# A change to a kernel

A Trainium2 kernel in raw Bass. Each change is traced through the code before it is run; then its result is given, and at the end why.

## The inputs

From the reference program:

~~~python
kernel_name = 'mk_flamingo_gated_d1_seqx_r4_5d6da5'
~~~

The reference program's inputs, by name, type and shape:

~~~text
x: float32 [4, 1024, 256]
ctx_1024: float32 [4, 154, 256]
g_xattn: float32 [1]
g_ffn: float32 [1]
L0_xattn_Wk: float32 [256, 256]
L0_xattn_Wv: float32 [256, 256]
L0_xattn_Wq: float32 [256, 256]
L0_xattn_Wo: float32 [256, 256]
L0_xattn_p_params: float32 [16, 9]
L0_ffn_gate_w: float32 [8, 256]
L0_ffn_correction_bias: float32 [8]
L0_ffn_Wg: float32 [8, 256, 128]
L0_ffn_Wu: float32 [8, 256, 128]
L0_ffn_Wd: float32 [8, 128, 256]
L0_ffn_Wg_s: float32 [256, 128]
L0_ffn_Wu_s: float32 [256, 128]
L0_ffn_Wd_s: float32 [128, 256]
~~~

## The kernel

This version passes the check below. Parts that the changes do not touch are left out, as marked.

~~~python
from contextlib import ExitStack
import concourse.bass as bass
import numpy as np
from concourse import mybir
F32 = mybir.dt.float32
F32R = mybir.dt.float32r
ALU = mybir.AluOpType
ACT = mybir.ActivationFunctionType
AX_X = mybir.AxisListType.X
P = 128
B, S, D = 4, 1024, 256
KL = 154
KPAD = 160
H, HD = 16, 16
DIST = 4
KM = P - DIST
K1 = KL - KM
E, I = 8, 128
NT = S // P
C = D // P
HALF = 512
NSTK = H // 2
PAIR = 2 * KL
NG = H // 4
# ... lines 25 to 29 left out
ROW = 64
KQ = 3 * HD
KS = KQ + 2
# ... lines 33 to 41 left out
def constants():
# ... lines 43 to 61 left out
    for name, n in (("lower4", 4), ("lower8", E)):
        a, b = np.divmod(np.arange(n * n)[None], n)
# ... lines 64 to 66 left out
def attention(nc, outer, ctx, x1, tg, t):
    def sb(name, shape, dt=F32, where=ctx):
        return where.enter_context(nc.sbuf_tensor(name, shape, dt))
    def sem(name):
        return outer.enter_context(nc.semaphore(name))
# ... lines 72 to 81 stand in the diff
    vb = sb("vb", [P, NG, 4, 32], where=outer)
    ex = sb("ex", [P, NEX, HALF], where=outer)
    raw = sb("raw", [P, NG, HALF], where=outer)
    dent = sb("dent", [P, H * HALF // P], where=outer)
    at = sb("at", [P, 2, HALF], where=outer)
# ... lines 87 to 89 left out
    xth, xtl = sb("xth", [P, C, HALF], F32R), sb("xtl", [P, C, HALF], F32R)
    qh, ql = sb("qh", [P, C, HALF], F32R), sb("ql", [P, C, HALF], F32R)
    kp = sb("kp", [P, C, KL])
    kh, kl = sb("kh", [P, C, KL], F32R), sb("kl", [P, C, KL], F32R)
    q_buf = {i: sb(f"qs{i}", [P, NSTK, HALF], F32R) for i in (0, 2)}
    d0 = [sb(f"d0{part}", [P, H, P], F32R) for part in ("h", "l")]
    d0s = [sb(f"d0s{part}", [P, H, 32], F32R) for part in ("h", "l")]
    d1 = [sb(f"d1{part}", [P, H, 32], F32R) for part in ("h", "l")]
# ... lines 98 to 108 left out
    idr = sb("idr", [P, P], F32R)
# ... lines 110 to 112 left out
    q_buf[1] = sb("qs1", [P, NSTK, HALF], F32R)
    k_buf = [sb(f"ks{i}", [P, NSTK, KL], F32R) for i in range(2)]
    k2 = sb("k2", [P, NSTK, P], F32R)
    vs = sb("vs", [P, D + 64])
    mx, nm = sb("mx", [P, TU, H]), sb("nm", [P, TU, 2 * H])
    mt = sb("mt", [2 * H, HALF], F32R)
    raw_first = sb("raw_first", [P, NG, HALF])
    raws = (raw_first, raw)
    wq = raw[:, 0, :].rearrange("p (c d) -> p c d", c=C)
    q_d = nc.dram_tensor("q_d", (NU, 2, P, C * HALF), F32).ap()
    k_d = nc.dram_tensor("k_d", (B, 2, P, C * KL), F32).ap()
# ... lines 124 to 134 stand in the diff
    xT_ps, xT_hi, work_free = sem("xT_ps"), sem("xT_hi"), sem("work_free")
    k_ps, kh_s, kl_s, v_ps = sem("k_ps"), sem("k_hi"), sem("k_lo"), sem("v_ps")
    q_ps, q_hi = sem("q_ps"), sem("q_hi")
    qd_out, kd_out = sem("q_stored"), sem("k_stored")
    qs_in, ks_in, ms_in = sem("qs_in"), sem("ks_in"), sem("ms_in")
    k2_s, v_s = sem("k2"), sem("v")
    sm_ps, mx_s = sem("scores_ps"), sem("mx")
    r_ps, relc_s, d_s = sem("rel_ps"), sem("relc"), sem("d")
    nmh_s, nm_s, mT_ps, mT_s = sem("nm_hi"), sem("nm"), sem("mT_ps"), sem("mT")
    st_ps, exp_s, pva_ps, pv_ps, raw_s = sem("sT_ps"), sem("exp"), sem("pva_ps"), sem("pv_ps"), sem("raw")
# ... lines 145 to 162 stand in the diff
        if u > 0:
            work_uses += [("y", u - 1, 0), ("y", u - 1, 1)]
    work_uses += [("y", NU - 1, 0), ("y", NU - 1, 1)]
    USE = {use: i for i, use in enumerate(work_uses)}
    def bank(*use):
        return W[USE[use] % 2]
    def freed(*use):
        return USE[use] + 1
# ... lines 171 to 173 left out
    def kept(u):
        return raws[u % 2]
    def qs(u):
        return q_buf[u % RQ]
# ... lines 178 to 184 stand in the diff
        eng.wait_ge(raw_s, NG * NU)
    def residual_done(eng):
        eng.wait_ge(work_free, len(work_uses))
    def sync(sp, load_weights):
        for dst, src in ((cst[:], t["cst"][:, 0:NKEPT]), (raw[:, 1, 0:P], t["cst"][:, NKEPT:NKEPT + P])):
            sp.dma_start(dst, src).then_inc(w_in, 16)
        sp.dma_start(x1[:, 0:TU, :], t["x"][0][:, 0:TU, :]).then_inc(x_first, 16)
        for dst, src in ((raw[:, 0, :], t["wq"].rearrange("p c d -> p (c d)")), (rel[:], t["rel"]), (gates[:], t["gates"])):
            sp.dma_start(dst, src).then_inc(w_in, 16)
        sp.dma_start(ctxb[:], t["ctx"][0]).then_inc(c_in, 16)
        sp.dma_start(wk[:], t["wk"]).then_inc(wk_in, 16)
        sp.dma_start(x1[:, TU:NT, :], t["x"][0][:, TU:NT, :]).then_inc(x_in[0], 16)
        sp.dma_start(wv[:], t["wv"]).then_inc(kv_in, 16)
        sp.dma_start(wo[:], t["wo"]).then_inc(kv_in, 16)
        def q_store(u, part):
            sp.dma_start(q_d[u, part], (qh, ql)[part][:].rearrange("p c n -> p (c n)").bitcast(F32)).then_inc(qd_out, 16)
# ... lines 201 to 239 stand in the diff
        def reciprocals_in(u):
# ... lines 241 to 304 stand in the diff
        def rstd_of(u):
            pool.wait_ge(mv_s, TU * (u + 1))
            nc.gpsimd.tensor_tensor(veps[:], mv[:, :, 1], con("eps"), ALU.add).then_inc(veps_s, 1)
            pool.wait_ge(veps_s, u + 1)
            if u > 0:
# ... lines 310 to 316 stand in the diff
        def values(b):
            pool.wait_ge(work_free, freed("v", b))
            if b > 0:
                pool.wait_ge(pv_ps, NG * 2 * b)
            nc.gpsimd.tensor_copy(va[:, :, 0:HD], vs[:, 0:D].rearrange("p (h d) -> p h d", h=H)).then_inc(v_s, 1)
            strip = con("strip").unsqueeze(1).unsqueeze(3).broadcast_to([P, NG, 4, HD])
            nc.gpsimd.tensor_tensor(vb[:, :, :, 0:HD], strip,
                                    vs[:, D:D + 64].rearrange("p (g d) -> p g d", g=NG).unsqueeze(2)
                                    .broadcast_to([P, NG, 4, HD]), ALU.mult).then_inc(v_s, 1)
        def rotated(b):
            n = 5 * b
            pool.wait_ge(relc_s, b + 1)
            shape = [P, 2 * H, 4, DIST]
            rot = con("rot").rearrange("p (r d) -> p r d", r=4).unsqueeze(1).broadcast_to(shape)
            nc.gpsimd.tensor_tensor(rotc[:], relc[:].unsqueeze(2).broadcast_to(shape), rot, ALU.mult).then_inc(rel_step, 1)
            pool.wait_ge(rel_step, n + 1)
            nc.gpsimd.tensor_tensor(rotc[:, :, :, 0:2], rotc[:, :, :, 0:2], rotc[:, :, :, 2:4], ALU.add).then_inc(rel_step, 1)
            pool.wait_ge(rel_step, n + 2)
            nc.gpsimd.tensor_tensor(relr[:], rotc[:, :, :, 0], rotc[:, :, :, 1], ALU.add).then_inc(rel_step, 1)
            pool.wait_ge(rel_step, n + 3)
            nc.gpsimd.tensor_copy(relr_h[:], relr[:]).then_inc(rel_step, 1)
            pool.wait_ge(rel_step, n + 4)
# ... lines 339 to 345 stand in the diff
                    part[:, tile * H:(tile + 1) * H, :].unsqueeze(2).broadcast_to([P, H, width // 4, 4]),
                    con(band).rearrange("p (a r) -> p a r", r=4).unsqueeze(1).broadcast_to([P, H, width // 4, 4]),
                    ALU.mult).then_inc(d_s, 1)
            def masked(out, causal, width):
                nc.gpsimd.tensor_tensor(out[:], out[:], con(causal).unsqueeze(1).broadcast_to([P, H, width]),
                                        ALU.add).then_inc(d_s, 1)
            pool.wait_ge(rel_step, 5 * b + 5)
            banded(d1[0], relr_h, 1, "band1", 32)
            pool.wait_ge(d_s, NDS * b + 1)
            masked(d1[0], "causal1", 32)
            banded(d1[1], relr_l, 1, "band1", 32)
            banded(d0[0], relr_h, 0, "band0", P)
            pool.wait_ge(d_s, NDS * b + 4)
            masked(d0[0], "causal0", P)
            banded(d0[1], relr_l, 0, "band0", P)
            pool.wait_ge(d_s, NDS * b + 6)
            for part in range(2):
                nc.gpsimd.tensor_copy(d0s[part][:, :, 0:DIST], d0[part][:, :, KM:P]).then_inc(d_s, 1)
        def unit(u):
            b = u // 2
            ahead = u < NU - 2
            if u % 2 == 0 and u > 0:
# ... lines 368 to 381 stand in the diff
        rstd_of(2)
        for u in range(NU):
            unit(u)
        return lambda: divide(NU - 2), lambda: divide(NU - 1)
    def scalar(act):
        act.wait_ge(w_in, 5 * 16)
        nc.scalar.activation(tg[:], gates[:], ACT.Tanh).then_inc(g_set, 1)
        nc.scalar.copy(idr[:], raw[:, 1, 0:P]).then_inc(const_set, 1)
# ... lines 390 to 393 left out
        def k_hi(b):
            act.wait_ge(work_free, freed("k", b))
            if b > 0:
                act.wait_ge(kd_out, 32 * b)
            nc.scalar.copy(kh[:], kp[:]).then_inc(kh_s, 1)
# ... lines 399 to 403 left out
                    act.wait_ge(r_ps, u // 2 + 1)
            nc.scalar.copy(qh[:, m, :], bank("q", u, m)[:]).then_inc(q_hi, 1)
        def short_chunk(b, a):
# ... lines 407 to 419 stand in the diff
                act.wait_ge(at_s, 2 * (u - 1))
            nc.scalar.copy(kept(u)[:, g, :], OT[:]).then_inc(raw_s, 1)
        def exponential(u, i):
            group = NG * u + i // 5
            n = NI * u + i
            short = i % 5 == 4
            if short and group > 0:
# ... lines 427 to 436 stand in the diff
                exponential(u, i)
                if i in (0, 1) and u % 2 == 0 and u > 0:
                    short_chunk(u // 2, i)
# ... lines 440 to 443 left out
                if ahead and i in X_HI:
                    x_hi(u + 2, X_HI.index(i))
                if ahead and i == K_HI and u % 2 == 0:
# ... lines 447 to 463 stand in the diff
    def vector(dve):
        dve.wait_ge(pool_set, 2)
        nc.vector.memset(va[:, :, HD:HD + 1], 1.0)
# ... lines 467 to 479 stand in the diff
            if u > 0:
                dve.wait_ge(veps_s, u)
                dve.wait_ge(xn_s, TU * u)
            for i in range(TU):
                nc.vector.bn_aggr(mv[:, i, :], stats[:, i, :]).then_inc(mv_s, 1)
        def normalised(u):
            dve.wait_ge(rstd_s, u + 1)
            if u > 0:
                dve.wait_ge(xT_ps, 2 * u)
            for i in range(TU):
                nc.vector.tensor_scalar(xn[:, i, :], x1[:, TU * u + i, :], mv[:, i, 0:1], rstd[:, i:i + 1],
                                        ALU.subtract, ALU.mult).then_inc(xn_s, 1)
        def x_lo(u, c):
            dve.wait_ge(xT_hi, 2 * u + c + 1)
            nc.vector.tensor_tensor(xtl[:, c, :], bank("x", u, c)[:], xth[:, c, :], ALU.subtract).then_inc(work_free, 1)
        def q_lo(u, m):
# ... lines 496 to 498 left out
            nc.vector.tensor_tensor(ql[:, m, :], bank("q", u, m)[:], qh[:, m, :], ALU.subtract).then_inc(work_free, 1)
        def k_in(b):
            dve.wait_ge(k_ps, b + 1)
            if b > 0:
                dve.wait_ge(kl_s, b)
            nc.vector.tensor_scalar(kp[:], bank("k", b)[:, 0:C * KL].rearrange("p (c k) -> p c k", c=C),
                                    rel[:, 2 * DIST:], None, ALU.add).then_inc(work_free, 1)
        def k_lo(b):
            dve.wait_ge(kh_s, b + 1)
            if b > 0:
                dve.wait_ge(kd_out, 32 * b)
            nc.vector.tensor_tensor(kl[:], kp[:], kh[:], ALU.subtract).then_inc(kl_s, 1)
        def rel_out(b):
            dve.wait_ge(r_ps, b + 1)
            if b > 0:
                dve.wait_ge(rel_step, 5 * (b - 1) + 1)
            for tile in range(2):
                done = nc.vector.tensor_copy(
                    relc[:, tile * H:(tile + 1) * H, :].rearrange("p (s a) d -> p a s d", a=2),
                    bank("r", b)[:, tile * ROW:(tile + 1) * ROW].rearrange("p (a s d) -> p a s d", a=2, s=NSTK))
                if tile == 1:
                    done.then_inc(relc_s, 1)
            dve.wait_ge(relc_s, b + 1)
            nc.vector.nop().then_inc(work_free, 1)
        def v_in(b):
            dve.wait_ge(v_ps, b + 1)
            if b > 0:
                dve.wait_ge(v_s, 2 * b)
            nc.vector.tensor_copy(vs[:], bank("v", b)[:, 0:D + 64]).then_inc(work_free, 1)
        def maximum(u, f):
# ... lines 529 to 553 stand in the diff
        def reciprocals(u):
            dve.wait_ge(den_in, 16 * (u + 1))
            nc.vector.reciprocal(dent[:], dent[:]).then_inc(rden_s, 1)
        def residual(u, pr):
            dve.wait_ge(y_ps, 2 * u + pr + 1)
            tile = TU * u + 2 * pr
            xs = x1[:, tile:tile + 2, :]
            nc.vector.scalar_tensor_tensor(xs, bank("y", u, pr)[:].rearrange("p (t d) -> p t d", t=2), tg[:, 0:1], xs,
                                           ALU.mult, ALU.add).then_inc(work_free, 1)
        def unit(u):
            ahead = u < NU - 2
# ... lines 565 to 578 stand in the diff
                    reciprocals(u - 1)
                if i == RV_OUT and ahead:
                    if u % 2:
                        v_in(u // 2 + 1)
                    else:
                        rel_out(u // 2 + 1)
                if u < NU - 3 and i in STATS:
                    tile_stats(u + 3, (2 * STATS.index(i), 2 * STATS.index(i) + 1))
                    if i == STATS[1]:
                        norm_stats(u + 3)
# ... lines 589 to 594 left out
        dve.wait_ge(x_first, 16)
# ... lines 596 to 599 left out
        nc.vector.scalar_tensor_tensor(wql[:], wq, SCALE, wqh[:], ALU.mult, ALU.subtract).then_inc(wq_set, 1)
        normalised(0)
# ... lines 602 to 604 left out
        nc.vector.tensor_tensor(relm[:], reld[:].unsqueeze(1).broadcast_to([P, 8, DIST]),
                                con("block").unsqueeze(2).broadcast_to([P, 8, DIST]), ALU.mult).then_inc(rel_set, 1)
        dve.wait_ge(rel_set, 2)
        nc.vector.tensor_copy(relh[:], relm[:]).then_inc(rel_set, 1)
        dve.wait_ge(rel_set, 3)
# ... lines 610 to 637 stand in the diff
        def residuals(u):
            for pr in range(2):
                residual(u, pr)
        return lambda: reciprocals(NU - 1), lambda: residuals(NU - 2), lambda: residuals(NU - 1)
    def tensor(pe):
        pe.wait_ge(const_set, 1)
        pe.wait_ge(wq_set, 2)
        ident = idr[:].bitcast(F32)
        def work(*use):
            if USE[use] > 1:
                pe.wait_ge(work_free, USE[use] - 1)
            return bank(*use)
        def transposes(u, c):
            w = work("x", u, c)
            pe.wait_ge(xn_s, TU * (u + 1))
            for j in range(TU):
                last_one = nc.tensor.transpose(w[:, j * P:(j + 1) * P], xn[:, j, c * P:(c + 1) * P], ident)
            last_one.then_inc(xT_ps, 1)
        def keys(b):
            pe.wait_ge(c_in, 16 * (b + 1))
            w = work("k", b)
            for m in range(2):
                for c in range(C):
                    last_one = nc.tensor.matmul(w[:, m * KL:(m + 1) * KL], wk[:, c, m * P:(m + 1) * P], ctxb[:, c, 0:KL],
                                                start=(c == 0), stop=(c == C - 1))
            last_one.then_inc(k_ps, 1)
        def values_in(b):
# ... lines 665 to 668 left out
            for j in range(4):
                for c in range(C):
                    last_one = nc.tensor.matmul(w[32 * j:32 * j + 32, D:D + 64], ctxb[:, c, KM:KM + 32],
                                                wv[:, c, :].rearrange("p (g j d) -> p g j d", g=NG, j=4)[:, :, j, :],
                                                start=(c == 0), stop=(c == C - 1))
            last_one.then_inc(v_ps, 1)
        def queries(u, m, pieces=range(C)):
            for c in pieces:
                if c == 0:
                    pe.wait_ge(work_free, freed("x", u, 1))
                    work("q", u, m)
                w = bank("q", u, m)
                for k, (wa, xa) in enumerate(((wql, xth), (wqh, xtl), (wqh, xth))):
                    last_one = nc.tensor.matmul(w[:], wa[:, c, m * P:(m + 1) * P], xa[:, c, :],
                                                start=(c == 0 and k == 0), stop=(c == C - 1 and k == 2))
                if c == C - 1:
                    last_one.then_inc(q_ps, 1)
        def relative(b):
            u = 2 * b
            pe.wait_ge(work_free, freed("q", u, 1))
            w = work("r", b)
            for tile in range(2):
                for m in range(2):
                    for k, (qa, ra) in enumerate(((ql, relh), (qh, rell), (qh, relh))):
                        col = tile * ROW + m * 8 * DIST
                        last_one = nc.tensor.matmul(w[:, col:col + 8 * DIST], qa[:, m, tile * P:(tile + 1) * P],
                                                    ra[:].rearrange("p s d -> p (s d)"), start=(k == 0), stop=(k == 2))
            last_one.then_inc(r_ps, 1)
        def fill(u, f):
            h, b = u % 2, u // 2
            tile, sp = fill_of(h, f)
# ... lines 700 to 728 stand in the diff
            for j in range(TU):
                last_one = nc.tensor.transpose(w[0:32, j * P:(j + 1) * P], nm[:, j, :], ident)
            last_one.then_inc(mT_ps, 1)
        def added(out, keys, q, corrections):
            for part in corrections:
# ... lines 734 to 762 stand in the diff
                                            start=(k == 0), stop=(k == 1))
            if h == 0:
                heads = slice(4 * g, 4 * g + 4)
                added(out, P, slice(KM, P), [part[:, heads, :] for part in d0s])
                last_one = added(out, P, slice(P, 2 * P), [part[:, heads, :] for part in d1])
            last_one.then_inc(st_ps, 1)
        def values(u, g, short):
            n = NI * u + 5 * g
            pe.wait_ge(exp_s, n + 4 + short)
            if not short:
                if u > 0 or g > 0:
# ... lines 774 to 780 stand in the diff
                last_one.then_inc(pva_ps, 1)
            else:
                q0 = KM if u % 2 == 0 else 0
                nc.tensor.matmul(OT[:, q0:HALF], vb[:, g, :, :].rearrange("p j d -> p (j d)"),
                                 ex[:, (n + 4) % NEX, q0:HALF], start=False, stop=True, skip_group_check=True)\
                    .then_inc(pv_ps, 1)
        def project(u, pr):
            pe.wait_ge(at_s, 2 * (u + 1))
            if u == 0 and pr == 0:
                pe.wait_ge(kv_in, 2 * 16)
            w = work("y", u, pr)
            for k in range(2):
                j = 2 * pr + k
                for g in range(2):
                    last_one = nc.tensor.matmul(w[:, k * D:(k + 1) * D], at[:, g, j * P:(j + 1) * P], wo[:, g, :],
                                                start=(g == 0), stop=(g == 1))
            last_one.then_inc(y_ps, 1)
        def unit(u):
# ... lines 799 to 818 stand in the diff
                    if u % 2:
                        values_in(b + 1)
                    else:
                        relative(b + 1)
                if i == NFILL + 1 and u < NU - 1:
                    max_T(u + 1)
                if i in (18, 19) and 0 < u < NU - 1:
# ... lines 826 to 835 stand in the diff
            transposes(1, c)
        pe.wait_ge(kv_in, 2 * 16)
        values_in(0)
        for m in range(2):
            queries(1, m)
        for f in range(NFILL):
            fill(0, f)
# ... lines 843 to 852 left out
def experts(nc, ctx, x1, tg, t, out, attend):
    (attend_sync, attend_gpsimd, attend_scalar, attend_vector, attend_tensor, scores_done, exp_done, raw_done,
     residual_done) = attend
    def sb(name, shape, dt=F32):
        return ctx.enter_context(nc.sbuf_tensor(name, shape, dt))
    def sem(name):
        return ctx.enter_context(nc.semaphore(name))
# ... lines 860 to 877 left out
    rows = sb("rows", [32 + E, HALF])
# ... lines 879 to 891 left out
    R = 3
    sg = sb("sg", [P, R, HALF])
    hh, hl = sb("hh", [P, R, HALF], F32R), sb("hl", [P, R, HALF], F32R)
    def bank(name):
        return ctx.enter_context(nc.psum_tensor(name, [P, HALF], F32))
# ... lines 897 to 899 left out
    PU = [bank("pu0"), bank("pu1")]
    w_in, c_in = [sem(f"wx_in{e}") for e in range(NE1)], sem("const_in")
    w_hi, w_lo, gst_s, tab_s = sem("wx_hi"), sem("wx_lo"), sem("router_set"), sem("tables_set")
    stat_s, mv_s, veps_s, rstd_s, xn_s = sem("stat_b"), sem("mv_b"), sem("veps_b"), sem("rstd_b"), sem("xn_b")
    t_ps, t_hi, misc_free = sem("xT_ps_b"), sem("xT_hi_b"), sem("misc_free")
    gl_ps, lgT_s, lg_ps, sc_s = sem("router_ps"), sem("router_out"), sem("logits_ps"), sem("scores_set")
# ... lines 906 to 909 left out
    waited = sem("waited_b")
# ... lines 911 to 913 left out
    RG = 2
# ... lines 915 to 954 left out
    def _(pool):
# ... lines 956 to 960 left out
        def rstd_of(n):
            pool.wait_ge(mv_s, TB * (n + 1))
            nc.gpsimd.tensor_tensor(veps[:], mv[:, :, 1], con("eps"), ALU.add).then_inc(veps_s, 1)
            pool.wait_ge(veps_s, n + 1)
            nc.gpsimd.tensor_tensor(rstd[:], veps[:], con("mhalf"), ALU.pow).then_inc(rstd_s, 1)
# ... lines 966 to 1028 left out
    def _(dve):
# ... lines 1030 to 1041 left out
        def norm_stats(n):
            for i in range(TB):
                nc.vector.bn_stats(stats[:, i, :], x1[:, n * TB + i, :]).then_inc(stat_s, 1)
            dve.wait_ge(stat_s, TB * (n + 1))
            dve.nop().then_inc(waited, 1)
            for i in range(TB):
                nc.vector.bn_aggr(mv[:, i, :], stats[:, i, :]).then_inc(mv_s, 1)
        def normalised(n):
            dve.wait_ge(rstd_s, n + 1)
            dve.wait_ge(t_ps, 2 * n)
            for i in range(TB):
                nc.vector.tensor_scalar(xn[:, i, :], x1[:, n * TB + i, :], mv[:, i, 0:1], rstd[:, i:i + 1],
                                        ALU.subtract, ALU.mult).then_inc(xn_s, 1)
        def x_lo(n, slot, chunks=range(C)):
            for c in chunks:
                dve.wait_ge(t_hi, 2 * n + c + 1)
                nc.vector.tensor_tensor(xl[:, slot, c, :], PM[:], xh[:, slot, c, :], ALU.subtract).then_inc(misc_free, 1)
# ... lines 1059 to 1062 left out
        def routing(n, part):
            at = [0 if part == 0 else 8]
# ... lines 1065 to 1106 left out
        def product(k, i):
# ... lines 1108 to 1110 left out
            done = nc.vector.tensor_tensor(sg[:, i % R, :], PU[i % RG][:], sg[:, i % R, :], ALU.mult)
# ... lines 1112 to 1169 left out
    def _(pe):
# ... lines 1171 to 1178 left out
        def transposes(n, chunks=range(C)):
            for c in chunks:
                pe.wait_ge(misc_free, 4 * n + c + 1)
                if c == 0:
                    pe.wait_ge(xn_s, TB * (n + 1))
                for j in range(TB):
                    last = nc.tensor.transpose(PM[:, j * P:(j + 1) * P], xn[:, j, c * P:(c + 1) * P], ident)
                last.then_inc(t_ps, 1)
# ... lines 1187 to 1219 left out
        def down(k, i):
# ... lines 1221 to 1225 left out
            for j in range(TB):
                q = slice(j * P, (j + 1) * P)
                y = PY[j // 2][:, (j % 2) * D:(j % 2 + 1) * D]
                for s, (ha, wa) in enumerate(split3((hh, hl), (wxh, wxl))):
                    last = nc.tensor.matmul(y, ha[:, i % R, q], wa[:, e, 2 * C * I:XW],
                                            start=(e == 0 and s == 0 and j % 2 == 0), stop=(e == NE1 - 1 and s == 2),
                                            skip_group_check=True)
# ... lines 1233 to 1261 left out
def program(nc, t, out):
    with ExitStack() as outer:
        x1 = outer.enter_context(nc.sbuf_tensor("x1", [P, B * NT, D], F32))
# ... lines 1265 to 1268 left out
def kernel(x, ctx_1024, g_xattn, g_ffn, L0_xattn_Wk, L0_xattn_Wv, L0_xattn_Wq, L0_xattn_Wo, L0_xattn_p_params,
# ... lines 1270 to 1273 left out
    def rows(w):
# ... lines 1275 to 1282 left out
    for at, many, one in ((0, L0_ffn_Wg, L0_ffn_Wg_s), (C * I, L0_ffn_Wu, L0_ffn_Wu_s)):
# ... lines 1284 to 1310 left out
~~~

## The check

Each version is built for the chip and then run in the instruction-level simulator with its race detector on. The run must end, and the outputs must be finite and agree with the reference within bounds. A version can fail by a data race, a semaphore race, a deadlock, NaN or inf, wrong values, a read of memory that it has not written, or a refusal by the build. The simulator fills memory that was never written with NaN and refuses most reads of bytes that still belong to an earlier tile.

## Change 1, to the kernel above

~~~diff
--- before.py
+++ after.py
@@ -72,10 +72,10 @@
     TU = NT // 2
     NU = 2 * B
     NI = 20
-    NEV = 3 * NG
     NFILL = TU * NSTK // 2
     NEX = 9
     RQ = 3
+    RM = 3
     gates = sb("gates", [P, 2], where=outer)
     wo = sb("wo", [P, 2, D], where=outer)
     va = sb("va", [P, H, 32], where=outer)
@@ -124,11 +124,11 @@
     den_d = nc.dram_tensor("den_d", (4, NG * HALF), F32).ap()
     rden_d = nc.dram_tensor("rden_d", (4, NG * HALF), F32).ap()
     W = [ctx.enter_context(nc.psum_tensor(f"work{i}", [P, HALF], F32)) for i in range(2)]
-    SM = ctx.enter_context(nc.psum_tensor("smax", [P, 2, HALF], F32))
-    ST = ctx.enter_context(nc.psum_tensor("sT", [P, 3, HALF], F32))
+    SM = ctx.enter_context(nc.psum_tensor("smax", [P, 3, HALF], F32))
+    ST = ctx.enter_context(nc.psum_tensor("sT", [P, 2, HALF], F32))
     OT = ctx.enter_context(nc.psum_tensor("oT", [P, HALF], F32))
     x_in, w_in, c_in = [sem(f"x_in{i}") for i in range(B)], sem("w_in"), sem("ctx_in")
-    wk_in, kv_in, x_first, fill_in = sem("wk_in"), sem("wv_wo_in"), sem("x_first_half_in"), sem("fill_in")
+    wk_in, kv_in, x_first, zero_s = sem("wk_in"), sem("wv_wo_in"), sem("x_first_half_in"), sem("q_zeroed")
     const_set, pool_set, wq_set, rel_set = sem("const_set"), sem("pool_set"), sem("wq_set"), sem("rel_set")
     rel_step, g_set = sem("rel_step"), sem("g_set")
     stat_s, mv_s, veps_s, rstd_s, xn_s = sem("stat"), sem("mv"), sem("veps"), sem("rstd"), sem("xn")
@@ -145,18 +145,20 @@
     shift_in, den_out, den_in, rden_s, rden_out, rden_in = sem("shift_in"), sem("den_out"), sem("den_in"), sem("rden"), sem("rden_out"), sem("rden_in")
     at_s, y_ps = sem("at"), sem("y_ps")
     NDS = 8
-    XN_AT, X_PE, X_HI, X_LO = 0, (1, 2), (2, 3), (3, 4)
-    K_PE, K_IN, K_HI, K_LO = 0, 1, 2, 3
+    XN_AT, X_PE, X_HI, X_LO = 15, 1, (1, 2), (2, 3)
+    K_PE, K_IN, K_HI, K_LO = 2, 3, 4, 5
     Q_PE, Q_HI, Q_LO = (4, 5, 6, 7), (6, 8), (7, 9)
-    RV_PE, RV_OUT, RECIP, STATS = 10, 11, 9, (13, 14)
-    work_uses = [("x", 0, 0), ("x", 0, 1), ("q", 0, 0), ("q", 0, 1), ("k", 0), ("r", 0), ("x", 1, 0), ("x", 1, 1),
+    RV_PE, RV_OUT, RECIP, STATS = 11, 12, 10, (12, 13)
+    work_uses = [("x", 0, 0), ("x", 0, 1), ("k", 0), ("q", 0, 0), ("q", 0, 1), ("r", 0), ("x", 1, 0), ("x", 1, 1),
                  ("v", 0), ("q", 1, 0), ("q", 1, 1), ("m", 0)]
     for u in range(NU):
         ahead = u < NU - 2
+        if ahead:
+            work_uses += [("x", u + 2, 0), ("x", u + 2, 1)]
         if ahead and u % 2 == 0:
             work_uses.append(("k", u // 2 + 1))
         if ahead:
-            work_uses += [("x", u + 2, 0), ("x", u + 2, 1), ("q", u + 2, 0), ("q", u + 2, 1)]
+            work_uses += [("q", u + 2, 0), ("q", u + 2, 1)]
             work_uses.append(("v", u // 2 + 1) if u % 2 else ("r", u // 2 + 1))
         if u < NU - 1:
             work_uses.append(("m", u + 1))
@@ -178,7 +180,7 @@
     def ks(b):
         return k_buf[b % 2]
     def scores_done(eng):
-        eng.wait_ge(st_ps, NEV * NU)
+        eng.wait_ge(st_ps, NI * NU)
     def exp_done(eng):
         eng.wait_ge(exp_s, NI * NU)
     def raw_done(eng):
@@ -201,39 +203,36 @@
         def q_stack(u):
             sp.wait_ge(qd_out, 32 * (u + 1))
             if u > 2:
-                sp.wait_ge(st_ps, NEV * (u - 2))
+                sp.wait_ge(st_ps, NI * (u - 2))
+            elif u > 0:
+                sp.wait_ge(zero_s, u)
             for r in range(3):
                 rows = q_d[u, r % 2].rearrange("(s d) (a n) -> a d s n", d=HD, a=2)
                 for a in range(2):
                     at_row = ROW * a + HD * r
                     sp.dma_start(qs(u)[at_row:at_row + HD, :, :].bitcast(F32), rows[a]).then_inc(qs_in, 16)
-        def k_stack(b):
+        def k_store(b):
             sp.wait_ge(kh_s, b + 1)
             sp.dma_start(k_d[b, 0], kh[:].rearrange("p c k -> p (c k)").bitcast(F32)).then_inc(kd_out, 16)
             sp.wait_ge(kl_s, b + 1)
             sp.dma_start(k_d[b, 1], kl[:].rearrange("p c k -> p (c k)").bitcast(F32)).then_inc(kd_out, 16)
+        def k_stack(b):
             sp.wait_ge(kd_out, 32 * (b + 1))
             if b > 1:
-                sp.wait_ge(st_ps, NEV * 2 * (b - 1))
+                sp.wait_ge(st_ps, NI * 2 * (b - 1))
             for r in range(3):
                 rows = k_d[b, r // 2].rearrange("(s d) (a k) -> a d s k", d=HD, a=2)
                 for a in range(2):
                     at_row = ROW * a + HD * r
                     sp.dma_start(ks(b)[at_row:at_row + HD, :, :].bitcast(F32), rows[a]).then_inc(ks_in, 16)
-        def m_stack(u):
-            sp.wait_ge(mT_s, u + 1)
-            for a in range(2):
-                for part in range(2):
-                    at_row = ROW * a + KQ + part
-                    sp.dma_start(qs(u)[at_row:at_row + 1, :, :].bitcast(F32),
-                                 mt[H * part + a:H * (part + 1):2, :].bitcast(F32)).then_inc(ms_in, 16)
         def divisors_out(u):
             sp.wait_ge(raw_s, NG * (u + 1))
             sp.dma_start(den_d.rearrange("j (g n) -> j g n", g=NG), kept(u)[HD::32, :, :]).then_inc(den_out, 16)
+            for j in range(4):
+                sp.dma_start(kept(u)[32 * j + HD:32 * j + 32, 0:2, :], kept(u)[32 * j:32 * j + HD, 2:4, :]).then_inc(shift_in, 16)
+        def divisors_in(u):
             sp.wait_ge(den_out, 16 * (u + 1))
             sp.dma_start(dent[:], den_d.rearrange("j (p n) -> (j p) n", p=32)).then_inc(den_in, 16)
-            for j in range(4):
-                sp.dma_start(kept(u)[32 * j + HD:32 * j + 32, 0:2, :], kept(u)[32 * j:32 * j + HD, 2:4, :]).then_inc(shift_in, 16)
         def reciprocals_out(u):
             sp.wait_ge(rden_s, u + 1)
             sp.dma_start(rden_d.rearrange("j (p n) -> (j p) n", p=32), dent[:]).then_inc(rden_out, 16)
@@ -241,64 +240,67 @@
             sp.wait_ge(rden_out, 16 * (u + 1))
             if u > 0:
                 sp.wait_ge(y_ps, 2 * u)
-            sp.dma_start(at[:].rearrange("p g n -> p (g n)"),
-                         rden_d.rearrange("j (k n) -> j k n", k=2).unsqueeze(2).broadcast_to([4, 2, HD, 2 * HALF]))\
-                .then_inc(rden_in, 16)
+            for j in range(4):
+                for k in range(2):
+                    sp.dma_start(at[32 * j + HD * k:32 * j + HD * (k + 1), :, :].rearrange("p g n -> p (g n)"),
+                                 rden_d[j:j + 1, 2 * k * HALF:2 * (k + 1) * HALF].broadcast_to([HD, 2 * HALF]))\
+                        .then_inc(rden_in, 16)
         def unit(u):
             ahead = u < NU - 2
             if ahead and u % 2 == 0:
+                k_store(u // 2 + 1)
+            if u > 0:
+                divisors_out(u - 1)
+            if ahead and u % 2 == 0:
                 k_stack(u // 2 + 1)
             if u > 0:
-                divisors_out(u - 1)
-                reciprocals_out(u - 1)
+                divisors_in(u - 1)
             if ahead:
                 sp.wait_ge(q_hi, 2 * (u + 3))
                 q_store(u + 2, 0)
+                sp.wait_ge(work_free, freed("q", u + 2, 1))
+                q_store(u + 2, 1)
+            if u > 0:
+                reciprocals_out(u - 1)
+            if ahead:
+                q_stack(u + 2)
             if u > 0:
                 reciprocals_in(u - 1)
-            if ahead:
-                sp.wait_ge(work_free, freed("q", u + 2, 1))
-                q_store(u + 2, 1)
-                q_stack(u + 2)
             if u % 2 and u < NU - 3:
                 sp.wait_ge(v_ps, u // 2 + 2)
                 sp.dma_start(ctxb[:], t["ctx"][u // 2 + 2]).then_inc(c_in, 16)
-            if u < NU - 1:
-                m_stack(u + 1)
             if u == NU - 2:
                 sp.wait_ge(qs_in, 6 * 16 * NU)
                 load_weights()
+        sp.wait_ge(x_in[0], 16)
+        sp.dma_start(x1[:, NT:2 * NT, :], t["x"][1]).then_inc(x_in[1], 16)
+        k_store(0)
         sp.wait_ge(q_hi, 2)
         q_store(0, 0)
         sp.wait_ge(work_free, freed("q", 0, 1))
         q_store(0, 1)
+        sp.wait_ge(pool_set, 7)
+        k_stack(0)
         q_stack(0)
-        sp.wait_ge(pool_set, 6)
-        k_stack(0)
-        zeros = k2[0:ROW - KS, :, :].rearrange("p s k -> p (s k)").bitcast(F32)
-        for i in range(RQ):
-            for a in range(2):
-                sp.dma_start(q_buf[i][ROW * a + KS:ROW * (a + 1), :, :].rearrange("p s n -> p (s n)").bitcast(F32)
-                             .rearrange("p (r k) -> p r k", r=4),
-                             zeros.unsqueeze(1).broadcast_to([ROW - KS, 4, NSTK * P])).then_inc(fill_in, 16)
-        for i in range(1, B):
-            sp.dma_start(x1[:, i * NT:(i + 1) * NT, :], t["x"][i]).then_inc(x_in[i], 16)
         sp.wait_ge(v_ps, 1)
         sp.dma_start(ctxb[:], t["ctx"][1]).then_inc(c_in, 16)
         sp.wait_ge(work_free, freed("q", 1, 1))
         q_store(1, 0)
         q_store(1, 1)
         q_stack(1)
-        m_stack(0)
+        for i in range(2, B):
+            sp.dma_start(x1[:, i * NT:(i + 1) * NT, :], t["x"][i]).then_inc(x_in[i], 16)
         for u in range(NU):
             unit(u)
         divisors_out(NU - 1)
+        divisors_in(NU - 1)
         reciprocals_out(NU - 1)
         reciprocals_in(NU - 1)
     def gpsimd(pool):
         nc.gpsimd.memset(va[:], 0.0).then_inc(pool_set, 1)
         nc.gpsimd.memset(vb[:], 0.0).then_inc(pool_set, 1)
         nc.gpsimd.memset(k2[:].bitcast(F32), 0.0).then_inc(pool_set, 1)
+        nc.gpsimd.memset(q_buf[0][:].bitcast(F32), 0.0).then_inc(pool_set, 1)
         for part, rest in zip(d0s, (NEG, 0.0)):
             nc.gpsimd.memset(part[:].bitcast(F32), rest).then_inc(pool_set, 1)
         pool.wait_ge(w_in, 5 * 16)
@@ -310,7 +312,7 @@
                 pool.wait_ge(xn_s, TU * u)
             nc.gpsimd.tensor_tensor(rstd[:], veps[:], con("mhalf"), ALU.pow).then_inc(rstd_s, 1)
         def divide(u):
-            pool.wait_ge(rden_in, 16 * (u + 1))
+            pool.wait_ge(rden_in, 128 * (u + 1))
             pool.wait_ge(shift_in, 64 * (u + 1))
             for g in range(2):
                 nc.gpsimd.tensor_tensor(at[:, g, :], kept(u)[:, g, :], at[:, g, :], ALU.mult).then_inc(at_s, 1)
@@ -339,7 +341,7 @@
             nc.gpsimd.tensor_tensor(relr_l[:], relr[:], relr_h[:], ALU.subtract).then_inc(rel_step, 1)
         def near(b):
             if b > 0:
-                pool.wait_ge(st_ps, NEV * (2 * b - 1))
+                pool.wait_ge(st_ps, NI * (2 * b - 1))
             def banded(out, part, tile, band, width):
                 nc.gpsimd.tensor_tensor(
                     out[:].rearrange("p h (a r) -> p h a r", r=4),
@@ -368,14 +370,18 @@
                 values(b)
             if u % 2 and ahead:
                 near(b + 1)
+            if u < NU - 3:
+                rstd_of(u + 3)
             if 0 < u < NU - 1:
                 divide(u - 1)
             if u % 2 == 0 and ahead:
                 rotated(b + 1)
-            if u < NU - 3:
-                rstd_of(u + 3)
+        def zeroed(i):
+            nc.gpsimd.memset(q_buf[i][:].bitcast(F32), 0.0).then_inc(zero_s, 1)
         rstd_of(0)
+        zeroed(1)
         rstd_of(1)
+        zeroed(2)
         rotated(0)
         near(0)
         values(0)
@@ -407,13 +413,20 @@
             rows = slice(ROW * a, ROW * a + KS)
             if a == 0:
                 act.wait_ge(ks_in, 6 * 16 * (b + 1))
+                act.wait_ge(pool_set, 7)
                 if b > 0:
-                    act.wait_ge(st_ps, NEV * 2 * b)
-                else:
-                    act.wait_ge(fill_in, 2 * RQ * 16)
+                    act.wait_ge(st_ps, NI * 2 * b)
             for par in range(2):
                 q = 32 * (2 * par + a)
                 nc.scalar.copy(k2[rows, par::2, q:q + K1], ks(b)[rows, par::2, KM:KL]).then_inc(k2_s, 1)
+        def m_stack(u):
+            act.wait_ge(mT_s, u + 1)
+            if u > 2:
+                act.wait_ge(st_ps, NI * (u - 2))
+            for a in range(2):
+                at_row = ROW * a + KQ
+                act.dma_start(qs(u)[at_row:at_row + 2, :, :].bitcast(F32), mt[H * a:H * (a + 1), :].bitcast(F32))\
+                    .then_inc(ms_in, 16)
         def raw_out(u, g):
             act.wait_ge(pv_ps, NG * u + g + 1)
             if u > 1:
@@ -427,10 +440,10 @@
                 act.wait_ge(pva_ps, group)
             elif i % 5 == 0 and group > 1:
                 act.wait_ge(pv_ps, group - 1)
-            act.wait_ge(st_ps, 3 * group + i % 5 // 2 + 1)
+            act.wait_ge(st_ps, n + 1)
             rows = P if short else KM
             q0 = KM if u % 2 == 0 and short else 0
-            nc.scalar.activation(ex[0:rows, n % NEX, q0:HALF], ST[0:rows, n % 3, q0:HALF], ACT.Exp).then_inc(exp_s, 1)
+            nc.scalar.activation(ex[0:rows, n % NEX, q0:HALF], ST[0:rows, n % 2, q0:HALF], ACT.Exp).then_inc(exp_s, 1)
         def unit(u):
             ahead = u < NU - 2
             for i in range(NI):
@@ -447,17 +460,20 @@
                     k_hi(u // 2 + 1)
                 if ahead and i in Q_HI:
                     q_out(u + 2, Q_HI.index(i))
+                if i == NFILL + 2 and u < NU - 1:
+                    m_stack(u + 1)
         for c in range(C):
             x_hi(0, c)
+        k_hi(0)
         for m in range(2):
             q_out(0, m)
-        k_hi(0)
         for c in range(C):
             x_hi(1, c)
         for m in range(2):
             q_out(1, m)
         for a in range(2):
             short_chunk(0, a)
+        m_stack(0)
         for u in range(NU):
             unit(u)
         return lambda: raw_out(NU - 1, 3)
@@ -467,13 +483,14 @@
         for j in range(4):
             last_one = nc.vector.memset(vb[32 * j:32 * j + K1, :, j, HD:HD + 1], 1.0)
         for buf in k_buf:
-            for a in range(2):
-                last_one = nc.vector.memset(buf[ROW * a + 32:ROW * (a + 1), :, :].bitcast(F32), 1.0)
+            last_one = nc.vector.memset(buf[:].bitcast(F32), 1.0)
         last_one.then_inc(pool_set, 1)
         def tile_stats(u, tiles=range(TU)):
             for i in tiles:
                 if i == 0 and u > 0:
                     dve.wait_ge(mv_s, TU * u)
+                    if u % 2 == 0:
+                        dve.wait_ge(x_in[u // 2], 16)
                 nc.vector.bn_stats(stats[:, i, :], x1[:, TU * u + i, :]).then_inc(stat_s, 1)
         def norm_stats(u):
             dve.wait_ge(stat_s, TU * (u + 1))
@@ -529,25 +546,29 @@
             h = u % 2
             tile, sp = fill_of(h, f)
             keys = P if h == 0 and tile == 0 else KL
-            dve.wait_ge(sm_ps, NFILL * u + f + 1)
-            if f == 0 and u > 0:
-                dve.wait_ge(nm_s, u)
-            nc.vector.reduce_max(mx[:, tile, 4 * sp:4 * sp + 4].rearrange("p (s a) -> p a s", a=2),
-                                 SM[:, :, 0:PAIR].rearrange("p a (s k) -> p a s k", s=2)[:, :, :, 0:keys],
-                                 AX_X).then_inc(mx_s, 1)
+            for a in range(2):
+                n = 2 * (NFILL * u + f) + a
+                dve.wait_ge(sm_ps, n + 1)
+                if f == 0 and a == 0 and u > 0:
+                    dve.wait_ge(nm_s, u)
+                nc.vector.reduce_max(mx[:, tile, a * NSTK + 2 * sp:a * NSTK + 2 * sp + 2],
+                                     SM[:, n % RM, 0:PAIR].rearrange("p (s k) -> p s k", s=2)[:, :, 0:keys],
+                                     AX_X).then_inc(mx_s, 1)
         def minus_max(u):
-            dve.wait_ge(mx_s, NFILL * (u + 1))
+            dve.wait_ge(mx_s, 2 * NFILL * (u + 1))
             if u > 0:
                 dve.wait_ge(mT_ps, u)
-            nc.vector.scalar_tensor_tensor(nm[:, :, 0:H].bitcast(F32R), mx[:], -2.0, mx[:], ALU.mult, ALU.add)\
+            parts = nm[:].rearrange("p t (a r s) -> p t a r s", a=2, r=2)
+            largest = mx[:].rearrange("p t (a s) -> p t a s", a=2)
+            nc.vector.scalar_tensor_tensor(parts[:, :, :, 0, :].bitcast(F32R), largest, -2.0, largest, ALU.mult, ALU.add)\
                 .then_inc(nmh_s, 1)
             dve.wait_ge(nmh_s, u + 1)
-            nc.vector.scalar_tensor_tensor(nm[:, :, H:2 * H], mx[:], -1.0, nm[:, :, 0:H],
+            nc.vector.scalar_tensor_tensor(parts[:, :, :, 1, :], largest, -1.0, parts[:, :, :, 0, :],
                                            ALU.mult, ALU.subtract).then_inc(nm_s, 1)
         def max_out(u):
             dve.wait_ge(mT_ps, u + 1)
             if u > 0:
-                dve.wait_ge(ms_in, 64 * u)
+                dve.wait_ge(ms_in, 32 * u)
             nc.vector.tensor_copy(mt[:], bank("m", u)[0:32, :]).then_inc(mT_s, 1)
             dve.wait_ge(mT_s, u + 1)
             nc.vector.nop().then_inc(work_free, 1)
@@ -565,14 +586,14 @@
             for i in range(NI):
                 if u < NU - 1 and i < NFILL:
                     maximum(u + 1, i)
-                if ahead and i == XN_AT:
-                    normalised(u + 2)
+                if u < NU - 3 and i == XN_AT:
+                    normalised(u + 3)
+                if ahead and i in X_LO:
+                    x_lo(u + 2, X_LO.index(i))
                 if ahead and i == K_IN and u % 2 == 0:
                     k_in(u // 2 + 1)
                 if ahead and i == K_LO and u % 2 == 0:
                     k_lo(u // 2 + 1)
-                if ahead and i in X_LO:
-                    x_lo(u + 2, X_LO.index(i))
                 if ahead and i in Q_LO:
                     q_lo(u + 2, Q_LO.index(i))
                 if i == RECIP and u > 0:
@@ -610,28 +631,28 @@
         nc.vector.tensor_tensor(rell[:], relm[:], relh[:], ALU.subtract).then_inc(rel_set, 1)
         for c in range(C):
             x_lo(0, c)
+        k_in(0)
         dve.wait_ge(x_in[0], 16)
         tile_stats(1)
         norm_stats(1)
+        k_lo(0)
         for m in range(2):
             q_lo(0, m)
-        k_in(0)
+        rel_out(0)
         normalised(1)
-        k_lo(0)
-        rel_out(0)
         for c in range(C):
             x_lo(1, c)
         v_in(0)
         for m in range(2):
             q_lo(1, m)
-        for i in range(1, B):
-            dve.wait_ge(x_in[i], 16)
-        tile_stats(2)
-        norm_stats(2)
         for f in range(NFILL):
             maximum(0, f)
+            if f in (5, 7):
+                tile_stats(2, (f - 5, f - 4))
         minus_max(0)
         max_out(0)
+        norm_stats(2)
+        normalised(2)
         dve.wait_ge(g_set, 1)
         for u in range(NU):
             unit(u)
@@ -700,29 +721,31 @@
             if f == 0:
                 pe.wait_ge(qs_in, 6 * 16 * (u + 1))
                 pe.wait_ge(ks_in, 6 * 16 * (b + 1))
-            if u > 0 or f > 0:
-                pe.wait_ge(mx_s, NFILL * u + f)
-            edge = tile if h == 0 else 2
+            n = 2 * (NFILL * u + f)
+            if n > 1:
+                pe.wait_ge(mx_s, n - 1)
+            edge = min(tile, 2) if h == 0 else 2
             keys = P if edge == 0 else KL
-            for s in (2 * sp, 2 * sp + 1):
+            if edge < 2 and f % 4 == 0:
+                pe.wait_ge(d_s, NDS * b + (NDS if edge == 0 else 3))
+            out = [SM[:, (n + a) % RM, 0:PAIR].rearrange("p (s k) -> p s k", s=2) for a in range(2)]
+            for s in range(2):
                 for a in range(2):
                     rows = slice(ROW * a, ROW * a + KQ)
-                    last_one = nc.tensor.matmul(SM[:, a, s % 2 * KL:s % 2 * KL + keys], qs(u)[rows, s, tile * P:(tile + 1) * P],
-                                                ks(b)[rows, s, 0:keys], start=True, stop=True)
-            if edge < 2:
-                if f % 4 == 0:
-                    pe.wait_ge(d_s, NDS * b + (NDS if edge == 0 else 3))
-                for a in range(2):
-                    both = SM[:, a, 0:PAIR].rearrange("p (s k) -> p s k", s=2)
-                    heads = slice(4 * sp + a, 4 * sp + 4, 2)
-                    for part in range(2):
-                        if edge == 0:
-                            last_one = nc.tensor.matmul(both[:, :, 0:P], idr[:], d0[part][:, heads, :], start=False, stop=True,
-                                                        skip_group_check=True)
-                        else:
-                            last_one = nc.tensor.matmul(both[:, :, KM:KL], idr[:], d1[part][:, heads, 0:K1], start=False,
-                                                        stop=True, skip_group_check=True)
-            last_one.then_inc(sm_ps, 1)
+                    done = nc.tensor.matmul(out[a][:, s, 0:keys], qs(u)[rows, 2 * sp + s, tile * P:(tile + 1) * P],
+                                            ks(b)[rows, 2 * sp + s, 0:keys], start=True, stop=True)
+                    if s == 1 and edge == 2:
+                        done.then_inc(sm_ps, 1)
+            for a in range(2) if edge < 2 else ():
+                heads = slice(4 * sp + a, 4 * sp + 4, 2)
+                for part in range(2):
+                    if edge == 0:
+                        done = nc.tensor.matmul(out[a][:, :, 0:P], idr[:], d0[part][:, heads, :], start=False, stop=True,
+                                                skip_group_check=True)
+                    else:
+                        done = nc.tensor.matmul(out[a][:, :, KM:KL], idr[:], d1[part][:, heads, 0:K1], start=False,
+                                                stop=True, skip_group_check=True)
+                done.then_inc(sm_ps, 1)
         def max_T(u):
             w = work("m", u)
             pe.wait_ge(nm_s, u + 1)
@@ -734,29 +757,27 @@
                 last = nc.tensor.matmul(out[0:keys, q], part, idr[:, q.start % P:(q.stop - 1) % P + 1], start=False,
                                         stop=True, skip_group_check=True)
             return last
-        def score_pair(u, s):
-            n = NI * u + 5 * (s // 2) + 2 * (s % 2)
+        def score_head(u, i):
+            n = NI * u + i
+            g, j = divmod(i, 5)
             h, b = u % 2, u // 2
             if n > 1:
                 pe.wait_ge(exp_s, n - 1)
-            if s == 0:
-                pe.wait_ge(ms_in, 64 * (u + 1))
-                pe.wait_ge(fill_in, 2 * RQ * 16)
-            for a in range(2):
-                rows = slice(ROW * a, ROW * a + KS)
-                last_one = nc.tensor.matmul(ST[0:KM, (n + a) % 3, :], ks(b)[rows, s, 0:KM], qs(u)[rows, s, :],
-                                            start=True, stop=True)
+            if i == 0:
+                pe.wait_ge(ms_in, 32 * (u + 1))
+            s, a = divmod(4 * g + j, 2)
+            rows = slice(ROW * a, ROW * a + KS)
+            last_one = nc.tensor.matmul(ST[0:KM, n % 2, :], ks(b)[rows, s, 0:KM], qs(u)[rows, s, :], start=True, stop=True)
             if h == 0:
-                for a in range(2):
-                    last_one = added(ST[:, (n + a) % 3, :], KM, slice(0, P), [part[:, 2 * s + a, 0:KM] for part in d0])
+                last_one = added(ST[:, n % 2, :], KM, slice(0, P), [part[:, 4 * g + j, 0:KM] for part in d0])
             last_one.then_inc(st_ps, 1)
         def score_short(u, g):
             n = NI * u + 5 * g + 4
             h, b = u % 2, u // 2
-            pe.wait_ge(exp_s, n - 2)
+            pe.wait_ge(exp_s, n - 1)
             if h == 0 and g == 0:
                 pe.wait_ge(k2_s, 4 * (b + 1))
-            out = ST[:, n % 3, :]
+            out = ST[:, n % 2, :]
             q0 = KM if h == 0 else 0
             for k in range(2):
                 last_one = nc.tensor.matmul(out[:, q0:HALF], k2[:, 2 * g + k, :], qs(u)[:, 2 * g + k, q0:HALF],
@@ -774,7 +795,7 @@
                     pe.wait_ge(raw_s, NG * u + g)
                 if u % 2 == 0 and g == 0:
                     pe.wait_ge(v_s, 2 * (u // 2 + 1))
-                    pe.wait_ge(pool_set, 6)
+                    pe.wait_ge(pool_set, 7)
                 for j in range(4):
                     last_one = nc.tensor.matmul(OT[32 * j:32 * j + 32, :], va[0:KM, 4 * g + j, :],
                                                 ex[0:KM, (n + j) % NEX, :], start=True, stop=True)
@@ -799,20 +820,24 @@
             b = u // 2
             ahead = u < NU - 2
             for i in range(NI):
-                if i % 5 in (0, 2):
-                    score_pair(u, 2 * (i // 5) + i % 5 // 2)
-                elif i % 5 == 4:
+                if i == 0 and u < NU - 1:
+                    fill(u + 1, 0)
+                    if ahead:
+                        transposes(u + 2, 0)
+                if i % 5 < 4:
+                    score_head(u, i)
+                else:
                     score_short(u, i // 5)
                 if i in (1, 3) and u > 0:
                     values(u - 1, NG - 1, i // 2)
                 if i > 5 and i % 5 in (1, 3):
                     values(u, i // 5 - 1, i % 5 // 2)
-                if u < NU - 1 and i < NFILL:
+                if u < NU - 1 and 0 < i < NFILL:
                     fill(u + 1, i)
                 if ahead and i == K_PE and u % 2 == 0:
                     keys(b + 1)
-                if ahead and i in X_PE:
-                    transposes(u + 2, X_PE.index(i))
+                if ahead and i == X_PE:
+                    transposes(u + 2, 1)
                 if ahead and i in Q_PE:
                     queries(u + 2, Q_PE.index(i) // 2, (Q_PE.index(i) % 2,))
                 if ahead and i == RV_PE:
@@ -826,10 +851,10 @@
                     project(u - 1, i - 18)
         for c in range(C):
             transposes(0, c)
+        pe.wait_ge(wk_in, 16)
+        keys(0)
         for m in range(2):
             queries(0, m)
-        pe.wait_ge(wk_in, 16)
-        keys(0)
         pe.wait_ge(rel_set, 4)
         relative(0)
         for c in range(C):
~~~

### Trace

1. Hunks in order.
- Constants: `NEV` out, `RM = 3` in.
- PSUM: `SM` 2→3 banks, `ST` 3→2; `fill_in` becomes `zero_s`.
- Step constants and `work_uses` reordered.
- `scores_done`, `q_stack`, `k_stack`, `near`, `short_chunk`: `st_ps` counted in `NI`.
- Sync: `k_store` split out, `m_stack` removed, `divisors_in` split out, `reciprocals_in` as 8 DMAs, zero-fill DMAs removed, x loads moved.
- Pool: memsets of `q_buf`, `pool_set` 6→7, `rden_in` 128, `rstd_of` moved.
- Act: new `m_stack`, `ST[n % 2]`, `k_hi(0)` earlier.
- DVE: whole `k_buf` memset, `x_in` wait, `maximum` per `a`, `nm` layout, `ms_in` 32, `normalised(u + 3)`.
- PE: `fill` on an `SM` ring, `score_head`, order of `keys` and `transposes`.

2. PSUM total: W 2 + SM 3 + ST 2 + OT 1 = 8 banks, which fits. SBUF does not grow.

3. `pool_set`: Pool increments va, vb, k2, `q_buf[0]`, two `d0s` = 6; DVE adds 1, total 7. Every new wait is on the full 7. DVE's `wait_ge(pool_set, 2)` comes before its own increment, so only Pool increments can meet it. One more Pool memset follows it than before; the order of the first two is unchanged.

4. `q_buf` zeroing. `q_stack(0)` follows `sp.wait_ge(pool_set, 7)`; `q_stack(1)` and `q_stack(2)` wait `zero_s` 1 and 2, matching `zeroed(1)`, `zeroed(2)`. Is act's `m_stack` write of rows 48:50 ordered after the memset? It waits `mT_s`, which follows `max_T`, `nm_s`, `mx_s`, `sm_ps`, and `fill` waits `qs_in >= 96 * (u + 1)`. That chain orders it.

5. `st_ps`: one increment per `score_head` or `score_short`, 20 per unit. `exponential` waits `n + 1`. `ST[n % 2]` was last read by exp n−2, done at `exp_s = n - 1`, which both score functions wait for. `q_stack(3)` waits 20, the end of unit 0, which read `q_buf[0]`.

6. `SM` ring in `fill`. `n = 2 * (NFILL * u + f)`, NFILL = 16, slots `(n + a) % 3`, wait `mx_s >= n - 1` when n > 1.
- f=0: n=0, slots 0 and 1, no wait.
- f=1: n=2, slots 2 and 0, wait `mx_s >= 1`; slot 0 was read by max 0, done at 1.
- f=2: n=4, slots 1 and 2, wait 3; slot 1 read by max 1, slot 2 by max 2, done at 3.
- Last, u=7, f=15: n=254, slots 2 and 0, wait 253; index 255 reuses the slot of 252, done at 253.
Max n−1 may still run, on slot (n−1)%3, a third bank. The ring holds.

7. `sm_ps`: two increments per fill. For edge 2 they sit on s=1, a=0 and s=1, a=1. Max n reads slot n%3 at `sm_ps >= n + 1` while PE writes slot (n+1)%3, a different bank. The Trainium skill, "TensorE: Matmul & The Clock Gate", states that matmuls complete in program order, so the s=0 write has landed. The two `a` row tiles (rows 0 and 64) write separate banks.

8. Written-bits in `fill` for edge < 2. Per bank: s=0 `start=True`, s=1 `start=True`, then `start=False` corrections over both s. The Trainium skill, "PSUM — Partial Sum Buffer", says `first_mm` clears the bits of the whole bank, so the correction would overwrite the s=0 columns instead of adding. The removed lines have the same sequence per bank, so `mx` for those heads was already built from the correction alone. `mx` is only a shift subtracted before exp, and it cancels in the division; it harms only by overflow. The printed lines give no score sizes, so this stays open, though the change does not alter it. `min(tile, 2)` makes tile 3 give edge 2, so its increments happen.

9. Layout of the maxima. `mx` column is now `a*8 + s` with s = `2*sp + {0,1}`. `nm` column is `a*16 + r*8 + s`, so after the transpose `mt[16a:16a+16]` holds rows (r, s). The destination `qs(u)[at_row:at_row + 2, :, :]` is [2, 8, 512], also (r, s). Element counts match, 8192 each. The destination takes partitions from dim 0 only; the source is 16 partitions. Whether the builder balances 2×8 against 16 with both sides in SBUF is not shown; the removed lines did 1×8 against 8.

10. Operands of `minus_max`. `parts[:, :, :, 0, :]` is [P, t=4, a=2, s=8] with steps 32, 16, 1; `largest` is [P, 4, 2, 8]. That is three free dims for `scalar_tensor_tensor`, though t and a merge on every operand (32 = 2·16, 16 = 2·8). The Trainium skill does not say how many dims this instruction accepts, which leaves a build risk.

11. `ms_in`: two DMAs per unit, 32. `score_head` waits `32 * (u + 1)`, `max_out` waits `32 * u`. `m_stack(u + 1)` waits `mT_s`, which follows `max_out(u + 1)` and its wait on `32 * (u + 1)`, so no increments mix. On act, `m_stack(u + 1)` at i=18 needs `max_T` at PE i=17, which needs only exp up to i=15 and DVE progress; `max_out`'s position is left out.

12. Divisors. `divisors_out` reads `kept(u)[HD::32, :, :]` (rows 16, 48, 80, 112, all g) into `den_d`, then at once issues `sp.dma_start(kept(u)[32 * j + HD:32 * j + 32, 0:2, :], ...)`, which writes rows 16:32 and so on, g 0:2. Row 16, g 0 and 1, is both read by the first DMA and written by the shift. Before the change `sp.wait_ge(den_out, 16 * (u + 1))` stood between them. That wait has moved into `divisors_in`, after the shifts. For u=0, in `unit(1)`: wait `raw_s >= 4`, read DMA, four shift DMAs, then `divisors_in(0)` with `den_out >= 16`. The Trainium skill, "DMA: Bandwidth & Descriptors", says nothing orders DMAs across the 16 engines and only the completion semaphore does. The read uses 4 engines, each shift 16. The divisor rows can be overwritten before they are read, and no wait closes this.

13. Prologue order, for deadlock. PE: x0, x0, `keys(0)`, q, q, r matches `work_uses`; DVE frees in the order `x_lo`, `k_in`, `q_lo`, `rel_out`. `norm_stats(2)` needs `veps_s >= 2` and `xn_s >= 8`, both met. `normalised(2)` needs `rstd_of(2)`, which follows `values(0)` on Pool. In the units, x(0) at i=0, x(1) at 1 and k at 2 are freed at DVE i=2, 3 (`x_lo` before `k_in`), matching the list. PE's `transposes(u + 2, 1)` at i=1 waits for the first y use of the unit before. `fill(u + 1, 1)` precedes it, so no cycle shows in the printed lines.

14. `rden_in`: 8 × 16 = 128 per unit, matching `divide`. `dent` in `divisors_in(u)` follows `reciprocals_in(u - 1)`'s wait on `rden_out`. `tile_stats(2)` waits `x_in[1]` at i=0.

15. Weighing. Step 12 is an unordered read and write of the same SBUF bytes, present on every schedule from `unit(1)` on. The build risks of steps 9 and 10 would come earlier but rest on unseen builder behaviour. The forecast is a data race on `kept(0)` rows 16, 48, 80 and 112, unless the detector treats DMAs of one queue as ordered.

Verdict before the run: it fails with a data race (chance of passing: 17 in 100).

### Result

The version failed with a data race.

~~~text
RaceCondition: Single-core race (core 0)
WRITE(raw_first) without proper synchronization with prior op READ(raw_first) that updates den_out to 16, but this WRITE only waited on den_out >= 0. Both are SDMA packets (numbered per (queue, engine) ring, over the whole run, in the order their producers registered them): prior is packets on HWDGE queue of SP (qSPDynamicHW) engines 0,1,2,3 (#55 on engine 0); current is packets on HWDGE queue of SP (qSPDynamicHW) engines 0,1,2,3,4,5,6,7,8,9,10,11,12,13,14,15 (#57 on engine 0): the two DMAs spray these bytes over their engines differently (or the simulator does not know which engine moves whic [cut]
Prior Instruction I-127 :  SP DMACopy wait:S[raw]>=4 out=[dt.float32@den_d_set:[[2048, 4], [1, 2048]]] in=[dt.float32@raw_first_set+32768:[[65536, 4], [1, 2048]]] queue=qSPDynamicHW mode=Copy oob_is_err=True cce_op=AluOpType.bypass single_packet=False ant_dge_precooked=False  update:S[den_out]+=16
Current Instruction I-129 :  SP DMACopy out=[dt.float32@raw_first_set+98304:[[2048, 16], [1, 1024]]] in=[dt.float32@raw_first_set+66560:[[2048, 16], [1, 1024]]] queue=qSPDynamicHW mode=Copy oob_is_err=True cce_op=AluOpType.bypass single_packet=False ant_dge_precooked=False  update:S[shift_in]+=16
Prior Instruction Traceback:
  File
~~~

## Trying a fix

Step 12 found this fault. I-127 is the `den_d` store that raises `den_out`, reading `raw_first`; I-129 is one of the shifts, waiting only on `den_out >= 0`. The repair places the shifts behind the existing full `den_out` wait in `divisors_in`, which keeps the new split.

~~~diff
--- before.py
+++ after.py
@@ -229,9 +229,9 @@
             sp.wait_ge(raw_s, NG * (u + 1))
             sp.dma_start(den_d.rearrange("j (g n) -> j g n", g=NG), kept(u)[HD::32, :, :]).then_inc(den_out, 16)
-            for j in range(4):
-                sp.dma_start(kept(u)[32 * j + HD:32 * j + 32, 0:2, :], kept(u)[32 * j:32 * j + HD, 2:4, :]).then_inc(shift_in, 16)
         def divisors_in(u):
             sp.wait_ge(den_out, 16 * (u + 1))
             sp.dma_start(dent[:], den_d.rearrange("j (p n) -> (j p) n", p=32)).then_inc(den_in, 16)
+            for j in range(4):
+                sp.dma_start(kept(u)[32 * j + HD:32 * j + 32, 0:2, :], kept(u)[32 * j:32 * j + HD, 2:4, :]).then_inc(shift_in, 16)
         def reciprocals_out(u):
             sp.wait_ge(rden_s, u + 1)
~~~

Every shift now follows `den_out >= 16 * (u + 1)`, so the divisor rows are read before row 16 of each group is overwritten. The shifts still number four per unit, so `divide` meets 64, and `divisors_in` is called for every unit, the last included. The added wait depends on no later work. The main risk is a hidden fault later in the run, such as `load_weights()`, which no longer follows `m_stack(NU - 1)` on the sync queue. Chance of passing: 71 in 100.

The patched version passed the check.

The run confirms the move: four shifts per unit behind the full `den_out` count, with no further fault showing for these inputs, the risk named around `load_weights()` included (not run on a chip). The patch cures the fault. It gives up only the early issue of the shifts, ahead of `k_stack` and of the wait on `den_out`; the split of `divisors_out` and `divisors_in` stays. No other printed place needs the same repair.

## Why change 1 failed

The rule comes from the Trainium skill, "DMA: Bandwidth & Descriptors": nothing orders DMAs across the 16 engines, and a dependent DMA must be issued after the completion semaphore. Within one ring a later packet's write does come after an earlier packet's read, but the message, which puts the read on engines 0 to 3 and the shift on all 16, says that the two DMAs spray these bytes over their engines differently, so ring order does not cover these bytes. Before the change, `sp.wait_ge(den_out, 16 * (u + 1))` stood between the read and the shifts. On a chip, without that wait, `den_d` could receive shifted values as divisors (not run).

The trace in hindsight. The forecast before the first run was right, and step 12 decided it. Three statements of the trace are false, none of which decided the result. Step 13 says `transposes(u + 2, 1)` waits for the first y use of the unit before. `work` waits for `work_free >= USE[use] - 1`, the release of the use two places earlier, and from u = 2 on that is the second y use, `("y", u - 2, 1)`; the first belongs to `transposes(u + 2, 0)`. Step 8 says `mx` for those heads came from the correction alone. That holds for edge 0 only; for edge 1 the correction covers `KM:KL`, and columns `0:KM` keep their scores. Step 8 also says that a wrong `mx` harms only by overflow. A shift far above the true scores can also make every exponential of a row underflow to zero, which leaves a zero divisor. Step 15's proviso is settled: the detector does not take these DMAs of one queue as ordered. The build risks of steps 9 and 10 are settled too, since the build accepted both operands. The overwritten columns of step 8 stand in the patched version as well; its pass shows no harm for these inputs in the simulator only. Steps 11 and 13 rested on left-out lines, the position of `max_out` among them; the patched version keeps that order and ran to its end.

To carry over. When a sequence of DMAs on one queue is split or reordered, list each wait that moves and check that a DMA touching bytes an earlier DMA writes, or writing bytes an earlier DMA reads, is still ordered after that earlier DMA's full completion, for instance by a wait on its full count, directly or through a chain of waits. A write after a read can do without it where each shared byte is read and then written on the same ring.
